# A change to a kernel

A Trainium2 kernel in raw Bass. Each change is traced through the code before it is run; then its result is given, and at the end why.

## The inputs

From the reference program:

~~~python
kernel_name = 'mk_conv_attn_hybrid_d2_conv_nhwc256_r2_70dcaf'
~~~

The reference program's inputs, by name, type and shape:

~~~text
x: float32 [32, 32, 32, 128]
L0_conv_Wq: float32 [128, 128]
L0_conv_bq: float32 [128]
L0_conv_Wk: float32 [128, 128]
L0_conv_bk: float32 [128]
L0_conv_Wv: float32 [128, 128]
L0_conv_bv: float32 [128]
L0_conv_Wo: float32 [128, 128]
L0_conv_bo: float32 [128]
L0_conv_logit_scale: float32 [8, 1, 1]
L0_conv_cpb_w1: float32 [256, 2]
L0_conv_cpb_b1: float32 [256]
L0_conv_cpb_w2: float32 [8, 256]
L1_attn_Wqkv: float32 [128, 384]
L1_attn_Wproj: float32 [128, 128]
L1_attn_bproj: float32 [128]
L1_ffn_gate_w: float32 [128, 8]
L1_ffn_gate_b: float32 [8]
L1_ffn_W1: float32 [8, 128, 256]
L1_ffn_b1: float32 [8, 256]
L1_ffn_W2: float32 [8, 256, 128]
L1_ffn_b2: float32 [8, 128]
~~~

## The kernel

This version passes the check below. Parts that the changes do not touch are left out, as marked.

~~~python
from contextlib import ExitStack
import concourse.bass as bass
import itertools
import numpy as np
from concourse import mybir
P = 128
IMAGES, SIDE, D = 32, 32, 128
TOKENS = SIDE * SIDE
TILES = TOKENS // P
ROWS = P // SIDE
HALF = TOKENS // 2
WS, SHIFT = 8, 4
WTOK = WS * WS
WINDOWS = TOKENS // WTOK
HA, DA = 8, 16
PAIRS = HA // 2
HB, DB = 4, 32
RG = 4
RADIUS = 32
E, HID = 8, 256
CH = HID // P
TOP = 2
GROUP = 4
FIRST_TILE = 2
# ... lines 25 to 31 stand in the diff
REGION = MOST + SLOTS
SPARE = E * SLOTS
BUFFER = E * REGION + SPARE
THRESHOLDS = MOST // SLOTS
MAX_TILES = TOP * MOST // SLOTS + E - 1
XSIDES = 3
# ... lines 38 to 47 stand in the diff
B1_AT = 2 * HID
B2_AT = B1_AT + CH
PACK_W = B2_AT + D
F32 = mybir.dt.float32
F32R = mybir.dt.float32r
BF16 = mybir.dt.bfloat16
I32 = mybir.dt.int32
U32 = mybir.dt.uint32
ALU = mybir.AluOpType
ACT = mybir.ActivationFunctionType
AX_X = mybir.AxisListType.X
EXP_LN_SET = "natural_log_exp_and_others"
GELU_SET = "gelu_and_others"
NORM_SHIFT = 20
LN2 = float(np.log(2.0))
NORM_CAP = 1e12
MASKED = -1e30
CONST = {}
def _columns():
    at = 0
    for name, width in (("identity", P), ("group_mean", P), ("head_ones", P), ("pair_mask", 2), ("earlier", P),
                        ("tri", E * E), ("mask_a", 4 * WTOK), ("mask_b", P), ("ones_a", DB), ("ones_b", DB),
                        ("thresholds", THRESHOLDS), ("tile_index", MAX_TILES), ("tile_rows", MAX_TILES),
# ... lines 71 to 75 left out
def shape_constants():
# ... lines 77 to 95 left out
    put("tile_index", rows(np.arange(MAX_TILES)))
    put("tile_rows", rows(SLOTS * np.arange(MAX_TILES)))
# ... lines 98 to 104 left out
    for bottom in range(2):
        for right in range(2):
            pair = win[3 * bottom, 2 * right:2 * right + 2]
            m = np.where(pair[:, :, None] != pair[:, None, :], -100.0, 0.0).reshape(P, WTOK)
# ... lines 109 to 116 left out
    table = tbl[::-1].T.astype(np.float32)
# ... lines 118 to 120 left out
    return c, table, unfold
def count(image, per, k):
    image, k = (image, k) if 0 <= image < IMAGES else ((0, 0) if image < 0 else (IMAGES, 0))
    v = image * per + k
    return v if v > 0 else None
class ExpertPair:
    def __init__(self, group, tiles, first):
        self.group, self.first = group, first
        self.members = [(m, first + m, k) for m, k in enumerate(tiles)]
        self.end = first + len(tiles)
def plan():
    group_of, last_image = [], []
    for g, size in enumerate(GROUPS):
        group_of += [g] * size
        last_image.append(len(group_of) - 1)
    pairs = []
    at = 0
    for g, size in enumerate(GROUPS):
        tiles = list(range(TOP * size * TOKENS // SLOTS + E - 1))
        for k in range(0, len(tiles), 2):
            pairs.append(ExpertPair(g, tiles[k:k + 2], at))
            at = pairs[-1].end
    last_tile = [max(p.end for p in pairs if p.group == g) for g in range(len(GROUPS))]
    slots, sums, ends, u, s = [], [], {}, 0, 0
    for i in range(PASSES):
        here = [None] * SLOTS_PER_PASS
        for n in range(SLOTS_PER_PASS):
            if u == len(pairs) or i >= PASSES - FREE_PASSES:
                continue
            ready = last_image[pairs[u].group] + 4
            if i > ready or (i == ready and n > 0):
                here[n] = u
                ends[pairs[u].group] = i
                u += 1
        slots.append(here)
        took = []
        while i < PASSES - FREE_PASSES and len(took) < (SUMS_PER_PASS if i >= TWO_SUMS_FROM else 1) and s < IMAGES:
            g = group_of[s]
            if u < len(pairs) and pairs[u].group <= g or ends.get(g, PASSES) >= i:
# ... lines 160 to 163 left out
    return group_of, last_image, pairs, last_tile, slots, sums, list(range(u, len(pairs))), s
def hybrid_kernel(nc, x, wq, bq, wk, bk, wv, bv, wo, bo, logit_scale, cpb_w1, cpb_b1, cpb_w2,
                  w_qkv, w_proj, b_proj, gate_w, gate_b, w_experts, consts, rel_table, unfold, out):
    scratch = nc.dram_tensor("rel_bias_scratch", [HA, REL * REL], F32)
    x_sorted = [nc.dram_tensor(f"x_sorted_{n}", [BUFFER, D], F32) for n in range(XSIDES)]
    y_sorted = [nc.dram_tensor(f"y_sorted_{n}", [BUFFER, D], F32) for n in range(YSIDES)]
    t2_kept = nc.dram_tensor("t2_kept", [IMAGES, P, TILES * D], F32)
# ... lines 171 to 174 left out
    group_of, last_image, pairs, last_tile, slots, sums, tail, first_tail_sum = plan()
    with ExitStack() as ctx:
        def sb(name, shape, dt=F32):
            return ctx.enter_context(nc.sbuf_tensor(name, shape, dt))
        def bank(name):
            return ctx.enter_context(nc.psum_tensor(name, [P, HALF], F32))
        def sem(name):
            return ctx.enter_context(nc.semaphore(name))
# ... lines 183 to 229 left out
        lg = sb("lg", [P, TILES, E])
        pr = sb("pr", [P, TILES, E])
        col_c = sb("col_c", [P, 3, TILES])
        cmp_c = [sb(f"cmp_c{n}", [P, TILES, E, E]) for n in range(2)]
        rank_c = sb("rank_c", [P, TILES, E])
        chosen16 = sb("chosen16", [P, TILES + 1, E], BF16)
        choice = sb("choice", [P, TOP, TILES, E])
        picked = sb("picked", [P, TOP, TILES, E])
        place = [sb(f"place{n}", [P, TILES + 1, E]) for n in range(2)]
        place_f = sb("place_f", [P, TOP * TILES])
        place_i = sb("place_i", [P, IMAGES, TOP * TILES], U32)
        weight = sb("weight", [P, IMAGES, TOP * TILES])
        seen = sb("seen", [1, E])
        over = sb("over", [1, E, THRESHOLDS])
        need_tiles = sb("need_tiles", [1, E])
        below = sb("below", [1, E, E])
        upto = sb("upto", [1, E])
        past = sb("past", [1, MAX_TILES, E])
        past_tiles = sb("past_tiles", [1, MAX_TILES, E])
        of_expert = sb("of_expert", [1, MAX_TILES])
# ... lines 250 to 256 stand in the diff
        xs_b += [flat[:, 0:SLOTS] for flat in qk_flat]
        wk_b += [flat[:, SLOTS:SLOTS + PACK_W] for flat in qk_flat]
        xe = sb("xe", [P, 2, SLOTS])
        hid = sb("hid", [P, 4, SLOTS])
        yo = sb("yo", [P, 2, SUB, D])
        yg = sb("yg", [P, 2, TOP * TILES, D])
        t2_back = sb("t2_back", [P, TILES, D])
        row_a, row_b, bo_s = (xe[:, 0, P * n:P * n + P] for n in range(3))
        row_rest = xe[:, 1, 0:2 * P].rearrange("p (n d) -> p n d", n=2)
        cw1_s = yo[0:2, 0, 0:HID // D, :].rearrange("p j d -> p (j d)")
        hid_s = hid[:, 0:2, 0:REL * REL]
        rel_s = hid[0:HA, 2, 0:REL * REL]
        tab_s = hid[0:2, 3, 0:REL * REL]
        yg_flat = yg[:, :, :, :].rearrange("p a j d -> p (a j d)")
        unf_s = yg_flat[0:WS, 0:HA * REL * WS].rearrange("p (y w) -> p y w", w=WS)
        fold_s = yg_flat[0:WS, 1024:1024 + WS * P]
        zero = t2_back[:, :, :].rearrange("p t d -> p (t d)")
        s_sb = [sb("s_sb_a", [P, HA, WTOK]), sb("s_sb_b", [P, HB, P])]
        mx_s = [sb("mx_a", [P, HA]), sb("mx_b", [P, HB])]
        p_sb = [sb("p_sb_a", [P, 4, P]), sb("p_sb_b", [P, 4, P])]
# ... lines 277 to 279 left out
        bank_m = ctx.enter_context(nc.psum_tensor("bank_m", [P, 2, HALF], F32))
        bank_to = ctx.enter_context(nc.psum_tensor("bank_to", [P, 2, HALF], F32))
        S = [bank_s[:, r, :] for r in range(RG)]
        T, O = bank_to[:, 0, :], bank_to[:, 1, :]
        means, spread = S[3][:, 0:2], S[3][:, 0:1]
        logits = S[2][:, 0:TILES * E]
        tail_banks = (bank_m[:, :, :], bank_s[:, 0:2, :], bank_s[:, 2:4, :], bank_to[:, :, :])
# ... lines 287 to 292 left out
        filled = [sem(f"filled_{n}") for n in range(YSIDES)]
# ... lines 294 to 318 left out
        y_out = [sem("y_out_0"), sem("y_out_1")]
# ... lines 320 to 322 left out
        def need(eng, s, image, per, kth):
            v = count(image, per, kth)
            if v is not None:
                eng.wait_ge(s, v)
        def need_half(eng, s, image, h, per, kth):
            if image >= IMAGES:
                eng.wait_ge(s, 2 * IMAGES * per)
            elif image >= 0 and (2 * image + 1 - h) * per + kth > 0:
                eng.wait_ge(s, (2 * image + 1 - h) * per + kth)
        def steps_done(eng, s, n):
            if n > 0:
                eng.wait_ge(s, min(n, IMAGES * TILES))
        def after(eng, s, v):
            if v > 0:
                eng.wait_ge(s, v)
        def on(image):
            return 0 <= image < IMAGES
        def tile_of(n):
            return n // TILES, (n % TILES + FIRST_TILE) % TILES
        def band_of(n):
            return n // TILES, (n % TILES + TILES // 2) % TILES
        def tiled(n):
            return 0 <= n < IMAGES * TILES
# ... lines 346 to 354 stand in the diff
        def buffer_of(q):
            if q < TAIL_FIRST:
                return q % 4, q // 4 + 1
            r = q - TAIL_FIRST
            b = 4 + r % 6 if r % 6 < 2 else (TAIL_FIRST + r % 6 - 2) % 4
            before = (TAIL_FIRST + 3 - b) // 4 if b < 4 else 0
            return b, before + r // 6 + 1
        tail_sums, late_sums, at = [[] for _ in tail], [], 0.0
        for c in range(first_tail_sum, IMAGES):
            at = max([at] + [n + 1 for n, u in enumerate(tail) if pairs[u].group == group_of[c]]) + PAIRS_PER_SUM
            (tail_sums[int(at)] if at < len(tail) else late_sums).append(c)
        block = ctx.enter_context(nc.Block())
        table_loads = [(tab_s, rel_table), (cw1_s, cpb_w1), (cb1_s[:], cpb_b1),
                       (cw2_s[:], cpb_w2.rearrange("(c p) n -> p c n", p=P)), (fold_s, unfold), (k[:], consts)]
        loads = [(wq_s[:], wq), (wk_s[:], wk), (wv_s[:], wv), (wo_s[:], wo),
                 (wqkv_s[:], w_qkv), (wp_s[:], w_proj), (gw_s[:], gate_w),
                 (cols[:, 0:1], bq), (cols[:, 1:2], bk), (cols[:, 2:3], bv), (cols[:, 3:4], logit_scale),
                 (row_b, b_proj.to_broadcast([P, P])), (bo_s, bo.to_broadcast([P, P])),
                 (gb_s[:], gate_b.to_broadcast([P, E]))]
# ... lines 374 to 380 stand in the diff
                eng.wait_ge(zeroed, 16 * (SPARE_DMAS + E * pair.group))
                zeros = x_sorted[side].ap()[E * REGION:E * REGION + SLOTS, :].rearrange("(p j) d -> p (j d)", p=P)
                for e in range(E):
                    row = eng.value_load(tiles[0:1, 2 * MAX_TILES + e:2 * MAX_TILES + e + 1],
                                        min_val=0, max_val=BUFFER - SLOTS)
                    rows = x_sorted[side].ap()[bass.ds(row, SLOTS), :].rearrange("(p j) d -> p (j d)", p=P)
                    eng.dma_start(rows, zeros).then_inc(zeroed, 16)
                eng.wait_ge(zeroed, 16 * (SPARE_DMAS + E * (pair.group + 1)))
            for m, q, kth in pair.members:
                b = buffer_of(q)[0]
                after(eng, yo_ready, q - (3 if q < TAIL_FIRST else 5))
                if b >= 4:
                    eng.wait_ge(s_ready[0], IMAGES * TILES)
                    eng.wait_ge(km_ready, IMAGES * TILES)
                row = eng.value_load(tiles[0:1, kth:kth + 1], min_val=0, max_val=BUFFER - SLOTS)
                expert = eng.value_load(tiles[0:1, MAX_TILES + kth:MAX_TILES + kth + 1], min_val=0, max_val=E - 1)
                rows = x_sorted[side].ap()[bass.ds(row, SLOTS), :].rearrange("(p j) d -> p (j d)", p=P)
                eng.dma_start(xs_b[b], rows).then_inc(tile_in[b], 16)
                weights = w_experts[bass.ds(expert, 1), :, :].rearrange("e p n -> (e p) n")
                eng.dma_start(wk_b[b], weights).then_inc(tile_in[b], 16)
        @block.sync
        def _(sp):
            for dst, src in table_loads:
                sp.dma_start(dst, src).then_inc(table_loaded, 16)
            def load_image(f):
                for r in range(ROWS):
                    for (p0, p1), (c0, c1) in col_pieces:
                        sp.dma_start(xin[SIDE * r + p0:SIDE * r + p1, :, :], x_rolled[f, r, c0:c1, :, :]).then_inc(x_in, 16)
            def load_residual(a, h):
                need_half(sp, ln_b, a - 1, h, LN_STEPS, 1)
                tiles = slice(4 * h, 4 * h + 4)
                for r in range(ROWS):
                    for (p0, p1), (c0, c1) in col_pieces:
                        sp.dma_start(x_res[SIDE * r + p0:SIDE * r + p1, tiles, :],
# ... lines 415 to 421 stand in the diff
                    sp.wait_ge(filled[side], 16 * FILLS)
                for m, q, kth in pair.members:
                    sp.wait_ge(yo_ready, q + 1)
                    row = sp.value_load(tiles[0:1, kth:kth + 1], min_val=0, max_val=BUFFER - SLOTS)
                    rows = y_sorted[side].ap()[bass.ds(row, SLOTS), :].rearrange("(p j) d -> p (j d)", p=P)
                    sp.dma_start(rows, yo[:, q % 2, :, :].rearrange("p j d -> p (j d)")).then_inc(y_out[q % 2], 16)
            def spill(c, h):
                need_half(sp, ln_c, c, h, LN_STEPS, 1)
                sp.dma_start(t2_kept.ap()[c, :, HALF * h:HALF * h + HALF],
                             t2[:, 4 * h:4 * h + 4, :].rearrange("p t d -> p (t d)")).then_inc(t2_out[h], 16)
            def bring_back(c):
                after(sp, summed, SUM_STEPS * c)
                for h in range(2):
                    sp.wait_ge(t2_out[h], 16 * (c + 1))
                if c == 0:
                    sp.wait_ge(zeroed, 16 * SPARE_DMAS)
                    for side in range(YSIDES):
                        sp.wait_ge(filled[side], 16 * FILLS)
                sp.dma_start(t2_back[:, :, :].rearrange("p t d -> p (t d)"), t2_kept.ap()[c, :, :]).then_inc(t2_in, 16)
            def store_image(c):
                sp.wait_ge(summed, SUM_STEPS * (c + 1))
                for r in range(ROWS):
                    for (p0, p1), (c0, c1) in col_pieces:
                        sp.dma_start(out_rolled[c, r, c0:c1, :, :],
                                     yg[SIDE * r + p0:SIDE * r + p1, c % 2, 0:TILES, :]).then_inc(stored[c % 2], 16)
            def fill(n):
                side, part = n // FILLS, n % FILLS
                rows = y_sorted[side].ap()[TOKENS * part:TOKENS * (part + 1), :].rearrange("(p j) d -> p (j d)", p=P)
                sp.dma_start(rows, zero).then_inc(filled[side], 16)
            load_image(0)
            for dst, src in loads:
                sp.dma_start(dst, src).then_inc(loaded, 16)
            sp.wait_ge(setup, RELS)
            sp.dma_start(scratch.ap(), rel_s).then_inc(bias_io, 16)
            sp.wait_ge(bias_io, 16)
            unfolded = bass.AP(scratch, 0, [[1, WS], [REL, HA * REL], [1, WS]])
            sp.dma_start(unf_s, unfolded).then_inc(bias_io, 16)
            sp.wait_ge(blank, 1)
            for side in range(XSIDES):
                for n in range(SPARE // TOKENS):
                    at = E * REGION + TOKENS * n
                    sp.dma_start(x_sorted[side].ap()[at:at + TOKENS, :].rearrange("(p j) d -> p (j d)", p=P),
# ... lines 464 to 476 stand in the diff
                    need(sp, xt_a_ready, f, 1, 1)
                    load_image(f + 1)
                if on(c):
                    spill(c, 1)
                for s in late:
                    store_image(s)
                if here[0] is not None:
                    store_pair(here[0])
                if first:
                    bring_back(first[0])
                if here[2] is not None:
                    load_pair(sp, here[2])
                if on(a):
# ... lines 490 to 498 stand in the diff
                if on(c):
                    spill(c, 0)
                if first:
                    store_image(first[0])
                if len(first) > 1:
                    bring_back(first[1])
            for s in sums[PASSES - 1][1:]:
                store_image(s)
            for u in tail[0:2]:
                load_pair(sp, u)
            bring_back(first_tail_sum)
            for n, u in enumerate(tail):
                store_pair(u)
                for c in tail_sums[n]:
                    bring_back(c + 1)
                    store_image(c)
            for c in late_sums:
                if c + 1 < IMAGES:
                    bring_back(c + 1)
                store_image(c)
            for n in range(2):
                sp.wait_ge(stored[n], 16 * IO_DMAS * IMAGES // 2)
        @block.tensor
        def _(pe):
            mm, tr = pe.matmul, pe.transpose
            pe.wait_ge(table_loaded, 16 * len(table_loads))
            for c in range(CH):
                last = mm(bank_m[:, c, 0:REL * REL], cw1_s[:, c * P:(c + 1) * P], tab_s, start=True, stop=True)
# ... lines 527 to 533 left out
            def unfold_table(rows):
                pe.wait_ge(bias_io, 32)
                for py in rows:
                    last = mm(bank_m[:, 0, :].rearrange("p (h n) -> p h n", h=HA), fold_s[:, py * P:py * P + P],
# ... lines 538 to 683 left out
            def window_values(tiles):
                for j, tile in enumerate(tiles):
# ... lines 686 to 704 left out
                    for ch in range(CH):
                        last = mm(banks[:, m, P * j:P * j + P], hid[:, CH * m + ch, P * j:P * j + P],
                                  w[:, HID + P * ch:HID + P * ch + P], start=(ch == 0), stop=(ch == CH - 1))
                last.then_inc(y_done, 1)
            def step(i, t):
                a, b, c, d, f = i, i - 1, i - 2, i - 3, i + 1
                n, nb = TILES * i + t, TILES * i + t - LAG
                into, mid, back = stage(i, t)
                def read_slots():
                    if into is not None:
                        after(pe, yo_ready, into.first)
                        for m, q, _ in into.members:
                            slots_in(q, bank_m[:, m, :])
                scores(i, t, n, nb)
                steps_done(pe, pt_copied[0], n)
                if tiled(nb - 1):
                    transposed_probs(1, nb - 1)
                if back is not None:
                    for m, q, _ in back.members:
                        expert_out(q, m, back.end, bank_m)
                if mid is not None:
# ... lines 726 to 733 stand in the diff
                if i < first_slots and tiled(n):
                    mm(bank_m[:, 0, :], ident, k[:, 0:HALF], start=True, stop=True)
                steps_done(pe, s_added[0], n + 1)
                steps_done(pe, s_added[1], nb + 1)
                if t == 0 and on(f):
                    image_in(f)
                if t == 2 and on(b):
                    banded(b, 1, 1, S[1], bk_ready)
                    banded(b, 1, 0, S[2], bq_ready)
                if t == 3 and on(b):
                    banded_values(b, 1, S[1])
                if t == 3 and on(c):
                    channel_major(ln_c, c, 1, xn_c[c % 2][:, 4:8, :], S[2], xt_c_ready)
                if t == 4 and on(d):
                    steps_done(pe, o_norm[0], n - 1)
                    steps_done(pe, o_norm[1], nb - 1)
                    places(d)
                if t == 4 and on(f):
                    queries_keys(f, 0)
                if t == 5 and on(f):
                    squared_norms(f, (2, 3))
# ... lines 755 to 776 left out
                    window_out(b, 0, S[0])
                if t == 4 and on(f):
                    queries_keys(f, 1)
                if t == 4 and i == -1:
                    unfold_table(range(0, WS // 2))
                if t == 5 and on(f):
                    squared_norms(f, (0, 1))
                if t == 5 and i == -1:
                    unfold_table(range(WS // 2, WS))
                if t == 6 and on(c):
                    banded_out(c, 0, S[1])
                if t == 7 and on(f):
                    window_values((6, 7))
                if t == 7 and on(a):
                    window_out(a, 1, S[3])
                steps_done(pe, o_norm[0], n - 1)
                steps_done(pe, o_norm[1], nb - 1)
                if t == 4:
                    need(pe, gate, d, GATE_STEPS, 16)
                if tiled(n - 1):
                    weighted_values_a(n - 1)
# ... lines 798 to 804 stand in the diff
            for i in range(-1, PASSES):
                for t in range(TILES):
                    step(i, t)
            if tail:
                need_half(pe, ln_b, IMAGES, 0, LN_STEPS, LN_STEPS)
                need(pe, gate, IMAGES, GATE_STEPS, GATE_STEPS)
                need(pe, o_norm[0], IMAGES, TILES, TILES)
                need(pe, o_norm[1], IMAGES, TILES, TILES)
                after(pe, yo_ready, TAIL_FIRST)
            for n in range(-1, len(tail)):
                banks = tail_banks[n % 4]
                if n >= 0:
                    pair = pairs[tail[n]]
                    for m, q, _ in pair.members:
                        hidden(q, m, pair.end, banks)
                if n + 1 < len(tail):
                    following = pairs[tail[n + 1]]
                    if n + 1 >= 4:
                        pe.wait_ge(yo_ready, pairs[tail[n - 3]].end)
                    for m, q, _ in following.members:
                        slots_in(q, tail_banks[(n + 1) % 4][:, m, :])
                if n >= 0:
                    for m, q, _ in pair.members:
                        expert_out(q, m, pair.end, banks)
        @block.scalar
        def _(act):
# ... lines 831 to 873 left out
            def window_values(f, kth, first, tiles, free):
                need(act, av_ready, f, 3, kth)
                need(act, o_ready[0], *free)
                for win in range(2):
                    src = S[0][WTOK * win:WTOK * win + WTOK, 0:P * tiles].rearrange("p (t j e c) -> p t j e c", t=tiles, j=PAIRS, e=2)
                    for side in range(2):
                        dst = v_a[WTOK * side:WTOK * side + WTOK, 2 * first:2 * first + 2 * tiles, :].rearrange(
                            "p (t w) (j e c) -> p t w j e c", w=2, j=PAIRS, e=2)
                        func(dst[:, :, win, :, side, :], src[:, :, :, side, :], ACT.Copy).then_inc(av_sb, 1)
# ... lines 883 to 910 left out
            def slots_copy(pair, banks):
                size = len(pair.members)
                act.wait_ge(tile_t, pair.end)
                after(act, z_ready, CH * pair.first)
                func(flat(xe[:, 0:size, :]), flat(banks[:, 0:size, :]), ACT.Copy).then_inc(xe_ready, size)
            def gelu(q, m, first, banks):
                w = wk_b[buffer_of(q)[0]]
                after(act, y_done, first)
                for ch in range(CH):
                    act.wait_ge(z_ready, CH * q + ch + 1)
                    func(hid[:, CH * m + ch, :], banks[:, ch, :], ACT.Gelu,
                         bias=w[:, B1_AT + ch:B1_AT + ch + 1]).then_inc(gelu_ready, 1)
            act.preload_act_table_set(EXP_LN_SET)
            act.wait_ge(ready, 3)
            def step(i, t):
                a, b, c, d, f = i, i - 1, i - 2, i - 3, i + 1
                n, nb = TILES * i + t, TILES * i + t - LAG
                into, mid, back = stage(i, t)
                mid_next = stage(i, t + 1)[1] if t + 1 < TILES else stage(i + 1, 0)[1]
                if tiled(nb - 1):
                    probs_copy(1, nb - 1)
                if mid is not None:
                    gelu(mid.first, 0, mid.first, bank_m)
                if t == 5 and on(f):
                    squares(f, 0)
                if mid is not None and len(mid.members) > 1:
# ... lines 937 to 944 stand in the diff
                    layer_rstd(ln_c, c, int(t == 2), mv_c, rs_c)
                if t == 3 and on(f):
                    group_rstd(f)
                if t == 2 and on(d):
                    need(act, gate, d, GATE_STEPS, 4)
                    func(pr[:, :, :], lg[:, :, :], ACT.Exp).then_inc(gate, 1)
                if t == 6 and on(f):
                    inverse_norms(f, 0)
                if t in (1, 4, 5, 6) and tiled(n):
                    probs(0, n)
                if t in (1, 5) and tiled(nb):
                    probs(1, nb)
                if t == 0 and on(f):
                    image_copy(f)
                if t == 2 and on(b):
                    banded_copy(b, 1, k_b, S[1], bk_ready, bk_sb, s_ready[1])
                if t == 3 and on(b):
                    banded_copy(b, 1, v_b, S[1], bv_ready, bv_sb, o_ready[1])
                if t == 4 and on(f):
                    queries_keys(f, 0)
                if t == 5 and on(f):
# ... lines 966 to 981 left out
                if t == 3 and on(c):
                    tokens_copy(c, 1)
                if t == 4 and on(f):
                    queries_keys(f, 1)
                if t == 5 and on(f):
                    log_norms(f, 0)
                if t == 6 and on(f):
                    window_values(f, 1, 2, 4, (a, TILES, 4))
                if t == 7 and on(b):
                    banded_copy(b, 0, k_b, S[2], bk_ready, bk_sb, s_ready[1])
                if t == 7 and on(f):
                    window_values(f, 2, 6, 2, (a, TILES, 6))
                if t == 0 and tiled(n):
                    probs(0, n)
                if t in (0, 2, 3, 6, 7) and tiled(nb):
                    probs(1, nb)
                if n > 0 and (tiled(n - 1) or tiled(nb - 1)):
                    inverse_sums(n - 1, nb - 1)
                if tiled(n):
                    probs_copy(0, n)
                if t == 4 and on(f):
# ... lines 1003 to 1009 stand in the diff
            for i in range(-1, PASSES):
                for t in range(TILES):
                    step(i, t)
            if tail:
                act.preload_act_table_set(GELU_SET)
            for n in range(-1, len(tail)):
                if n >= 0:
                    pair = pairs[tail[n]]
                    for m, q, _ in pair.members:
                        gelu(q, m, pair.first, tail_banks[n % 4])
                if n + 1 < len(tail):
                    slots_copy(pairs[tail[n + 1]], tail_banks[(n + 1) % 4])
                if n >= 0 and n + 2 < len(tail):
                    load_pair(act, tail[n + 2])
        @block.gpsimd
        def _(pool):
            pool.memset(v_a[:, :, :], 0.0).then_inc(setup_act, 1)
            pool.memset(zero, 0.0).then_inc(blank, 1)
            pool.wait_ge(ready, 3)
            def masked_keys(n, h):
                a, ta = tile_of(n)
# ... lines 1031 to 1042 left out
            def scatter(d, n):
                pool.wait_ge(gate, GATE_STEPS * (d + 1))
                if group_of[d] >= XSIDES:
                    pool.wait_ge(tile_t, last_tile[group_of[d] - XSIDES])
                pool.indirect_dma_start(out=x_sorted[group_of[d] % XSIDES].ap(),
                                        out_offset=bass.IndirectOffsetOnAxis(ap=place_i[:, d, n:n + 1], axis=0),
                                        in_=xn_c[d % 2][:, n % TILES, :], in_offset=None).then_inc(scattered, 16)
            def gather(c, n):
                done, side = last_tile[group_of[c]], group_of[c] % YSIDES
                if n == 0:
                    for k in range(2):
                        pool.wait_ge(y_out[k], 16 * ((done + 1 - k) // 2))
                    after(pool, stored[c % 2], 16 * IO_DMAS * (c // 2))
                pool.indirect_dma_start(out=yg[:, c % 2, n, :], out_offset=None, in_=y_sorted[side].ap(),
# ... lines 1057 to 1063 left out
            def step(i, t):
                d = i - 3
                n, nb = TILES * i + t, TILES * i + t - LAG
                now, before = sums[i] if i >= 0 else [], sums[i - 1] if i > 0 else []
                def share(lo, hi, k):
                    return range(lo + (hi - lo) * k // 4, lo + (hi - lo) * (k + 1) // 4)
                def moves(k):
                    if t >= 5 and on(d):
                        scatter(d, 4 * (t - 5) + k)
                        if i >= IMAGES:
                            apart()
                    if t == 0 and on(d - 1):
                        scatter(d - 1, 12 + k)
                        if i >= IMAGES:
                            apart()
                    first = (0, 4, 8, 12, 16) if len(now) == 1 else (0, 6, 12, 16, 16)
                    if now and 1 <= t <= 4:
                        for row in share(first[t - 1], first[t], k):
                            gather(now[0], row)
                            if i >= IMAGES:
                                apart()
                    first = (0, 6, 8, 10, 12)
                    if len(now) > 1 and t >= 4:
                        for row in share(first[t - 4], first[t - 3], k):
                            gather(now[1], row)
                            if i >= IMAGES:
                                apart()
                    if len(before) > 1 and t == 0:
                        for row in share(12, TOP * TILES, k):
                            gather(before[1], row)
                            if i >= IMAGES:
# ... lines 1095 to 1100 left out
                if tiled(nb):
                    below_max(1, nb)
                moves(1)
                for h in range(2):
                    if tiled(n + 1):
                        masked_keys(n + 1, h)
                moves(2)
                steps_done(pool, o_ready[1], nb)
                moves(3)
            for i in range(-1, PASSES):
                if i == IMAGES:
                    pool.wait_ge(xt_a_ready, IMAGES)
                for t in range(TILES):
                    step(i, t)
            for k in range(12, TOP * TILES):
                scatter(IMAGES - 1, k)
                apart()
            for c in sums[PASSES - 1][1:]:
                for k in range(12, TOP * TILES):
                    gather(c, k)
                    apart()
# ... lines 1122 to 1128 stand in the diff
            tt, ts, stt = dve.tensor_tensor, dve.tensor_scalar, dve.scalar_tensor_tensor
            dve.wait_ge(table_loaded, 16 * len(table_loads))
            dve.wait_ge(setup, 1)
            for c in range(CH):
                ts(hid_s[:, c, :], bank_m[:, c, 0:REL * REL], cb1_s[:, c:c + 1], 0.0, ALU.add, ALU.max).then_inc(setup, 1)
            dve.wait_ge(setup_act, 2)
            ts(rel_s, rel_s, 1.0, None, ALU.add).then_inc(setup, 1)
            dve.wait_ge(setup, RELS - 2)
            dve.reciprocal(rel_s, rel_s).then_inc(setup, 1)
            dve.wait_ge(setup, RELS - 1)
            ts(rel_s, rel_s, 16.0, None, ALU.mult).then_inc(setup, 1)
            dve.wait_ge(loaded, 16 * len(loads))
            ts(cols[:, 4:5], cols[:, 3:4], float(np.log(100.0)), None, ALU.min).then_inc(scale_capped, 1)
            dve.memset(eps5[:, 0:1], 1e-5)
            dve.memset(eps5[:, 1:2], 2.0 ** -64)
            dve.memset(eps5[:, 3:4], NORM_SHIFT * LN2 / 2)
            dve.wait_ge(scale_capped, 1)
            ts(eps5[:, 2:3], cols[:, 4:5], NORM_SHIFT * LN2 / 2, None, ALU.add)
            dve.wait_ge(setup_act, 3)
            ts(cols[:, 6:7], cols[:, 5:6], NORM_CAP, None, ALU.mult).then_inc(ready, 3)
            def output_rows():
# ... lines 1150 to 1173 left out
            def window_bias():
                dve.wait_ge(setup, UNFOLDED)
                for kind in range(4):
                    a = CONST["mask_a"][0] + kind * WTOK
                    last = tt(bias_a[:, kind, :, :], bank_m[:, 0, :].rearrange("p (h n) -> p h n", h=HA),
# ... lines 1179 to 1181 left out
            def residual(s, n, h, src, old, new, ready):
                need_half(dve, s, n - h, 1 - h, LN_STEPS, LN_STEPS)
                need_half(dve, ready, n, h, 1, 1)
                tiles = slice(4 * h, 4 * h + 4)
                tt(new[:, tiles, :].rearrange("p t d -> p (t d)"), src, old[:, tiles, :].rearrange("p t d -> p (t d)"),
# ... lines 1187 to 1242 left out
            def unit_vectors(f, n):
                need(dve, rn_ready, f, 2, 1 if n >= 2 else 2)
                cap = cols[:, 6:7] if n < 2 else NORM_CAP
                here = qk_a[f % 2][:, n, :]
                stt(here, sq_a[:, n, :], cap, here, ALU.min, ALU.mult).then_inc(qn_ready, 1)
# ... lines 1248 to 1287 left out
            def gate_places(d):
                g = group_of[d]
                if d == 0 or group_of[d - 1] != g:
# ... lines 1291 to 1294 left out
                tt(place[d % 2][:, :, :], O[:, 0:(TILES + 1) * E].rearrange("p (t e) -> p t e", e=E),
                   start.to_broadcast([P, TILES + 1, E]), ALU.add).then_inc(gate, 1)
            def gate_choices(d):
                def step(n):
                    need(dve, gate, d, GATE_STEPS, n)
                for n in range(TOP):
                    ts(choice[:, n, :, :], rank_c[:, :, :], float(n), None, ALU.is_equal).then_inc(gate, 1)
                step(18)
                tt(picked[:, :, :, :], choice[:, :, :, :], pr[:, None, :, :].to_broadcast([P, TOP, TILES, E]),
                   ALU.mult).then_inc(gate, 1)
                step(19)
                dve.tensor_reduce(weight[:, d, :].rearrange("p (n t) -> p n t", n=TOP), picked[:, :, :, :], AX_X,
                                  ALU.add).then_inc(gate, 1)
                step(20)
                tt(picked[:, :, :, :], choice[:, :, :, :], place[d % 2][:, None, 0:TILES, :].to_broadcast([P, TOP, TILES, E]),
                   ALU.mult).then_inc(gate, 1)
                step(21)
                dve.tensor_reduce(place_f[:, :].rearrange("p (n t) -> p n t", n=TOP), picked[:, :, :, :], AX_X,
                                  ALU.add).then_inc(gate, 1)
                step(22)
                dve.tensor_copy(place_i[:, d, :], place_f[:, :]).then_inc(gate, 1)
# ... lines 1316 to 1327 stand in the diff
                tt(over[:, :, :], const("thresholds", 1)[:, None, :].to_broadcast([1, E, THRESHOLDS]),
                   seen[:, :, None].to_broadcast([1, E, THRESHOLDS]), ALU.is_lt).then_inc(tabled, 1)
                step(3)
                dve.tensor_reduce(need_tiles[:, :], over[:, :, :], AX_X, ALU.add).then_inc(tabled, 1)
                step(4)
                tt(below[:, :, :], need_tiles[:, None, :].to_broadcast([1, E, E]),
                   const("upto", 1).rearrange("p (e f) -> p e f", e=E), ALU.mult).then_inc(tabled, 1)
                step(5)
                dve.tensor_reduce(upto[:, :], below[:, :, :], AX_X, ALU.add).then_inc(tabled, 1)
                step(6)
                shape = [1, MAX_TILES, E]
                tt(past[:, :, :], upto[:, None, :].to_broadcast(shape), const("tile_index", 1)[:, :, None].to_broadcast(shape),
                   ALU.is_le).then_inc(tabled, 1)
                step(7)
                tt(past_tiles[:, :, :], past[:, :, :], need_tiles[:, None, :].to_broadcast(shape), ALU.mult).then_inc(tabled, 1)
                dve.tensor_reduce(of_expert[:, :], past[:, :, :], AX_X, ALU.add).then_inc(tabled, 1)
                step(8)
                dve.tensor_reduce(skipped[:, :], past_tiles[:, :, :], AX_X, ALU.add).then_inc(tabled, 1)
                step(9)
                stt(in_region[:, :], of_expert[:, :], float(REGION), const("tile_rows", 1), ALU.mult, ALU.add).then_inc(tabled, 1)
                step(11)
                stt(from_row[:, :], skipped[:, :], -float(SLOTS), in_region[:, :], ALU.mult, ALU.add).then_inc(tabled, 1)
                step(12)
                dve.tensor_copy(here[:, 0:MAX_TILES], from_row[:, :]).then_inc(tabled, 1)
                ts(here[:, MAX_TILES:2 * MAX_TILES], of_expert[:, :], float(E - 1), None, ALU.min).then_inc(tabled, 1)
            def slots_back(q, m, banks):
                w = wk_b[buffer_of(q)[0]]
                dve.wait_ge(y_done, q + 1)
                after(dve, y_out[q % 2], 16 * (q // 2))
# ... lines 1357 to 1397 left out
            def step(i, t):
                a, b, c, d, f = i, i - 1, i - 2, i - 3, i + 1
                n, nb = TILES * i + t, TILES * i + t - LAG
                into, mid, back = stage(i, t)
# ... lines 1402 to 1419 left out
                if back is not None:
                    for m, q, _ in back.members:
                        slots_back(q, m, bank_m)
# ... lines 1423 to 1459 left out
                if t == 4:
                    if on(b):
                        layer_norm_stats(ln_b, b, 0, t1[b % 2], st_b, mv_b)
                    if on(d):
                        gate_choices(d)
                        if last_image[group_of[d]] == d:
                            tile_table(group_of[d], d)
# ... lines 1467 to 1508 left out
def kernel(x, L0_conv_Wq, L0_conv_bq, L0_conv_Wk, L0_conv_bk, L0_conv_Wv, L0_conv_bv, L0_conv_Wo, L0_conv_bo,
# ... lines 1510 to 1532 left out
    args.append(nc.dram_tensor("out_0_dram", (IMAGES, SIDE, SIDE, D), F32, kind="ExternalOutput").ap())
    hybrid_kernel(nc, *args)
    return run_bass_kernel_spmd(nc, [feeds], core_ids=[0]).results[0]["out_0_dram"]
~~~

## The check

Each version is built for the chip and then run in the instruction-level simulator with its race detector on. The run must end, and the outputs must be finite and agree with the reference within bounds. A version can fail by a data race, a semaphore race, a deadlock, NaN or inf, wrong values, a read of memory that it has not written, or a refusal by the build. The simulator fills memory that was never written with NaN and refuses most reads of bytes that still belong to an earlier tile. The race detector takes semaphore waits and drains, with what follows from them, as order. Queue order serves between TensorE's matmuls and transposes, except in the row-tile case below; on another engine it does not order a compute instruction's write after an earlier compute instruction's read, whatever the distance. It also counts as data races, when nothing orders them, two engines on one PSUM bank and 32-partition quadrant, reads included; two matmuls from different row tiles of one tiling mode into one bank and quadrant; and two Pool instructions in which different Q7 cores both read or both write the same 16 partitions, the cores being counted from each operand's start partition. A wait on an engine's compute instruction covers its earlier compute instructions. Most reads of SBUF or PSUM bytes last written under another tensor's name are refused, padding included.

## Change 1, to the kernel above

~~~diff
--- before.py
+++ after.py
@@ -25,7 +25,7 @@
 LAG = 12
 PASSES = IMAGES + 3
 REL = 2 * WS - 1
-GROUPS = (7, 7, 6, 5, 5, 2)
+GROUPS = (7, 7, 6, 5, 4, 3)
 SLOTS = 512
 SUB = SLOTS // P
 MOST = max(GROUPS) * TOKENS
@@ -38,10 +38,12 @@
 PAUSE = 4
 FREE_PASSES = 1
 YSIDES = 3
+UNPAUSED = 5
+TABLES = 3
 SPARE_DMAS = XSIDES * SPARE // TOKENS
 FILLS = BUFFER // TOKENS
 FILLS_PER_PASS = 12
-SLOTS_PER_PASS = 3
+SLOTS_PER_PASS = 4
 SUMS_PER_PASS = 2
 TWO_SUMS_FROM = 29
 PAIRS_PER_SUM = 2.0
@@ -250,7 +252,7 @@
         skipped = sb("skipped", [1, MAX_TILES])
         in_region = sb("in_region", [1, MAX_TILES])
         from_row = sb("from_row", [1, MAX_TILES])
-        table = [sb(f"table{n}", [1, 2 * MAX_TILES + E], I32) for n in range(2)]
+        table = [sb(f"table{n}", [1, 2 * MAX_TILES + E], I32) for n in range(TABLES)]
         qk_flat = [qk[:, :, :].rearrange("p a n -> p (a n)") for qk in qk_a]
         xs_b = [sb(f"xs{n}", [P, SUB, D])[:, :, :].rearrange("p j d -> p (j d)") for n in range(4)]
         wk_b = [sb(f"wk_e{n}", [P, PACK_W])[:, :] for n in range(4)]
@@ -346,9 +348,9 @@
         def stage(i, t):
             def slot(j, n):
                 return pairs[slots[j][n]] if 0 <= j < PASSES and slots[j][n] is not None else None
-            into = slot(i, 0) if t == 1 else slot(i, 1) if t == 3 else slot(i, 2) if t == 6 else None
-            mid = slot(i, 0) if t == 2 else slot(i, 1) if t == 4 else slot(i, 2) if t == 7 else None
-            back = slot(i, 0) if t == 3 else slot(i, 1) if t == 5 else slot(i - 1, 2) if t == 0 else None
+            into = slot(i, (t - 1) // 2) if t % 2 == 1 else None
+            mid = slot(i - 1, 3) if t == 0 else slot(i, t // 2 - 1) if t % 2 == 0 else None
+            back = slot(i - 1, 3) if t == 1 else slot(i, (t - 3) // 2) if t % 2 == 1 else None
             return into, mid, back
         first_slots = min(i for i, here in enumerate(slots) if here != [None] * SLOTS_PER_PASS)
         TAIL_FIRST = pairs[tail[0]].first if tail else pairs[-1].end
@@ -374,7 +376,7 @@
         RELS, UNFOLDED, BIASED, SPLIT = 7, 8, 9, 17
         def load_pair(eng, u):
             pair = pairs[u]
-            side, tiles = pair.group % XSIDES, table[pair.group % 2]
+            side, tiles = pair.group % XSIDES, table[pair.group % TABLES]
             if u == 0 or pairs[u - 1].group != pair.group:
                 eng.wait_ge(tabled, TABLE_STEPS * (pair.group + 1))
                 eng.wait_ge(scattered, 16 * TOP * TILES * (last_image[pair.group] + 1))
@@ -415,7 +417,7 @@
                                      x_rolled[a, r, c0:c1, tiles, :]).then_inc(xr_in[h], 16)
             def store_pair(u):
                 pair = pairs[u]
-                side, tiles = pair.group % YSIDES, table[pair.group % 2]
+                side, tiles = pair.group % YSIDES, table[pair.group % TABLES]
                 if pair.group >= YSIDES:
                     sp.wait_ge(summed, SUM_STEPS * (last_image[pair.group - YSIDES] + 1))
                 else:
@@ -464,13 +466,14 @@
                                  zero).then_inc(zeroed, 16)
             for i in range(-1, PASSES):
                 a, b, c, f = i, i - 1, i - 2, i + 1
-                before, here = slots[i - 1] if i > 0 else [None] * 3, slots[i] if i >= 0 else [None] * 3
+                none = [None] * SLOTS_PER_PASS
+                before, here = slots[i - 1] if i > 0 else none, slots[i] if i >= 0 else none
                 first = sums[i] if i >= 0 else []
                 late = sums[i - 1][1:] if i > 0 else []
                 if on(a):
                     load_residual(a, 1)
-                if before[2] is not None:
-                    store_pair(before[2])
+                if before[3] is not None:
+                    store_pair(before[3])
                 if here[1] is not None:
                     load_pair(sp, here[1])
                 if on(f + 1):
@@ -490,9 +493,13 @@
                     load_residual(a, 0)
                 if here[1] is not None:
                     store_pair(here[1])
+                if here[3] is not None:
+                    load_pair(sp, here[3])
                 if i >= 0:
                     for n in range(FILLS_PER_PASS * i, min(FILLS_PER_PASS * (i + 1), YSIDES * FILLS)):
                         fill(n)
+                if here[2] is not None:
+                    store_pair(here[2])
                 following = slots[i + 1][0] if i + 1 < PASSES else None
                 if following is not None:
                     load_pair(sp, following)
@@ -726,8 +733,6 @@
                     hidden(mid.first, 0, mid.end, bank_m)
                 if mid is not None and len(mid.members) > 1:
                     hidden(mid.first + 1, 1, mid.end, bank_m)
-                if t == 6:
-                    read_slots()
                 if n == 0:
                     pe.wait_ge(rows_split, SPLIT)
                     pe.wait_ge(setup, BIASED)
@@ -798,7 +803,7 @@
                 steps_done(pe, pt_copied[1], nb)
                 if tiled(nb - 1):
                     weighted_values_b(nb - 1)
-                if t in (1, 3):
+                if t % 2 == 1:
                     read_slots()
                 if tiled(n):
                     transposed_probs(0, n)
@@ -937,8 +942,6 @@
                     gelu(mid.first + 1, 1, mid.first, bank_m)
                 if mid is not None:
                     act.preload_act_table_set(EXP_LN_SET)
-                if t == 6 and into is not None:
-                    slots_copy(into, bank_m)
                 if t == 5 and on(b):
                     layer_rstd(ln_b, b, 0, mv_b, rs_b)
                 if t in (2, 7) and on(c):
@@ -1003,7 +1006,7 @@
                     squares(f, 1)
                 if t == 0 and on(b):
                     layer_rstd(ln_b, b, 1, mv_b, rs_b)
-                if t in (1, 3) and into is not None:
+                if t % 2 == 1 and into is not None:
                     slots_copy(into, bank_m)
                 if mid_next is not None:
                     act.preload_act_table_set(GELU_SET)
@@ -1122,7 +1125,7 @@
             for c in range(first_tail_sum, IMAGES):
                 for k in range(TOP * TILES):
                     gather(c, k)
-                    if group_of[c] < len(GROUPS) - 1:
+                    if c < IMAGES - UNPAUSED:
                         apart()
         @block.vector
         def _(dve):
@@ -1316,12 +1319,12 @@
             def tile_table(g, c):
                 def step(n):
                     dve.wait_ge(tabled, TABLE_STEPS * g + n)
-                here = table[g % 2]
+                here = table[g % TABLES]
                 total = place[c % 2][0:1, TILES, :]
                 need(dve, gate, c, GATE_STEPS, 16)
-                if g >= 2:
+                if g >= TABLES:
                     for n in range(2):
-                        dve.wait_ge(y_out[n], 16 * ((last_tile[g - 2] + 1 - n) // 2))
+                        dve.wait_ge(y_out[n], 16 * ((last_tile[g - TABLES] + 1 - n) // 2))
                 tt(seen[:, :], total, const("base", 1), ALU.subtract).then_inc(tabled, 1)
                 dve.tensor_copy(here[:, 2 * MAX_TILES:], total).then_inc(tabled, 1)
                 step(2)
~~~

### Trace

1. Hunks in order.
 - `GROUPS` becomes (7, 7, 6, 5, 4, 3).
 - `UNPAUSED = 5`, `TABLES = 3`, `SLOTS_PER_PASS = 4`.
 - `table` gets a third int32 tensor.
 - `stage` is rewritten: into at odd t, mid at even t, back at odd t (bank_m, xe, hid, yo).
 - `load_pair`, `store_pair`, `tile_table` index `table` by `% TABLES`.
 - The SP pass stores `before[3]`, loads `here[3]`, stores `here[2]`.
 - PE loses the t == 6 `read_slots`, and its late one runs at each odd t. ACT does the same with `slots_copy`.
 - Pool's tail pauses only for `c < IMAGES - UNPAUSED`.

2. Sizes. The groups sum to 32. MOST = 7168, REGION = 7680, BUFFER = 65536, FILLS = 64 and MAX_TILES = 28 + 7 = 35, all as before. Tiles per group are 4·size + 7: 35, 35, 31, 27, 23, 19, in all 170. Pairs are 18, 18, 16, 14, 12, 10, in all 88. The new table adds 78·4 = 312 bytes per partition; most allocations are left out, and the growth is small.

3. `plan` by hand. PASSES = 35, and slots are used up to i = 33. The last images are 6, 13, 19, 24, 28, 31, so ready is 10, 17, 23, 28, 32, 35.
 - Group 0: one pair at 10, four each at 11 to 14, one at 15; end 15.
 - Group 1: one at 17, four each at 18 to 21, one at 22; end 22.
 - Group 2: one at 23, twelve at 24 to 26, three at 27; end 27.
 - Group 3: one at 28, twelve at 29 to 31, one at 32; end 32.
 - Group 4: slot 0 of pass 32 is taken and n > 0 is barred there, so four pairs at 33. The tail is pairs 70 to 87, 18 pairs, with TAIL_FIRST = 128 + 8 = 136.
 No finished group ends in slot 3.

4. Sums. Images 0 to 6 go in passes 16 to 22 and 7 to 12 in 23 to 28; then [13,14], [15,16], [17,18], [19], [20,21] in 29 to 33. `first_tail_sum` is 22, as far as the printed half of that loop shows. The earlier first sum raises a question about `bring_back(0)`, which waits `filled` for all sides: are all 192 fills issued on SP before it? With 12 a pass, passes 0 to 15 issue exactly 192, and pass 16 holds the `bring_back`. Nothing is to spare, but `ends.get(g, PASSES) >= i` bars pass 15. The zeros in `t2_back` are therefore overwritten only after every fill has completed.

5. `stage`. Into is slot 0, 1, 2, 3 at t = 1, 3, 5, 7. Mid is slot 0, 1, 2 at t = 2, 4, 6, and slot 3 at t = 0 of the next pass. Back is slot 0, 1, 2 at t = 3, 5, 7, and slot 3 at t = 1 of the next pass. At i = -1 the guard `0 <= j < PASSES` returns None. The last slot 3 (pass 33) finishes at pass 34, t = 1, before `after(pe, yo_ready, TAIL_FIRST)`. ACT's `mid_next` at t = 7 reads `stage(i + 1, 0)[1]`, which is slot(i, 3), so the Gelu table is active for the t = 0 gelu.

6. bank_m at odd t: does the new pair's `slots_in` overwrite an undrained result? PE issues `expert_out`, then later `read_slots`, which holds `after(pe, yo_ready, into.first)`. For pair 2 (first = 4) it waits yo_ready 4, so DVE has read pair 1 out. From pass 0 on, no other pass-time user of bank_m is visible except the matmul under `i < first_slots`, which stops before pass 10. The Trainium skill makes two engines on one PSUM bank and quadrant an error; the `yo_ready` wait keeps DVE and PE apart here.

7. xe and hid. `slots_copy` waits `z_ready, CH * pair.first`, so the earlier pair's hidden matmuls have read xe. `gelu` waits `y_done, first` before rewriting hid. Neither depends on t.

8. Deadlock through SP, a middle pass such as 19. The order is: load_residual(a,1); store before[3]; load here[1]; load_image; spill(c,1); late stores; store here[0]; bring_back; load here[2]; load_residual(a,0); store here[1]; load here[3]; fills; store here[2]; load following; spill(c,0); store_image(first[0]); a second bring_back if the pass has two sums.
 - A load of tile q waits yo_ready q − 3, that is, the pair two earlier. here[1] needs before[3] (t = 1) and is used at t = 3. here[2] needs here[0] (t = 3), used at t = 5. here[3] needs here[1] (t = 5), used at t = 7. following needs here[2] (t = 7), used at t = 1.
 - `slots_back` waits `y_out[q % 2], 16 * (q // 2)`, the store of tile q − 2. Back at t = 7 needs here[1] stored; before that SP passes `load_residual(a, 0)`, whose ln_b step is DVE's t == 3 residual add. Back at t = 1 needs here[2] stored, issued ahead of the following load.
 Each wait points to an earlier step.

9. Could a late `store_image` (passes 30 to 34) hold up load here[2], now wanted at t = 5? DVE's sum lines are left out. Already before the change, `slots_back` of here[1] at t = 5 needed here[0]'s store, which stands behind the same late store. So that sum had to come before DVE's t = 5 `slots_back`, and PE's new read does not ask for it earlier.

10. Tables. `tile_table(3)` writes table[0] in pass 27 after y_out for last_tile[0] = 35: 16·18 and 16·17. Those stores follow all of SP's value_loads of group 0. table[2] is first written for g = 2, with no older reader; g = 5 waits for group 2. Writer and both readers use the same modulus. In the tail ACT loads group 4 pairs without its own `tabled` wait, but yo_ready q − 5 follows DVE's table writes and the `zeroed` wait through tile_in.

11. Side reuse. Group 3 stores wait summed for 7 images (finished around pass 22), group 4 for 14 (29 or 30), group 5 for 20 (32 or 33). Scatter of images 29 to 31 from pass 32 waits tile_t of group 2, done in 27. Gathers at pass 23 wait y_out of group 1, whose last pair is stored in pass 22.

12. Tail. With TAIL_FIRST = 136, r = 2 takes buffer 0, last used by q = 132, and the load waits yo_ready 133. r = 3 waits 134 for q = 133. From r = 6 each buffer comes back after six tiles, and yo_ready q − 5 covers it. Sums 22 to 28 land at n = 2, 4, 6, 10, 12, 14, 16, the rest late. Each group 4 sum comes after tail pair 7 is stored.

13. Pauses. `apart` is defined in lines left out. Gathers 27 to 31 now go without it, as gathers in passes before IMAGES already do. Their order rests on `y_out` and `stored[c % 2]` in `gather`, which stay.

14. Weighing. No fault was found. The riskiest new access is the transposed read into bank_m and xe at each odd t, closed by `after(pe, yo_ready, into.first)`. The first `bring_back`, with no fill to spare, comes next. What risk remains lies in the unseen DVE order and the definition of `apart`. The forecast is a pass.

Verdict before the run: it passes the check (chance of passing: 82 in 100).

### Result

The version deadlocked.

~~~text
DeadlockException: Deadlock detected!
simulate(): machine quiescent with 8 timeline(s) still parked — deadlock:
  Core 0: SP waits for an instruction of its own.
  Core 0: SP is stuck at I-2437 (DMACopy, kernel.py:442): filled_2 (Sem111) is 832 and must be >= 1024. SP I-2447 (DMACopy, kernel.py:452) would add 16, but comes 9 instructions after this wait, on the same engine; 11 more instructions would add to it.
  Core 0: PE is stuck at I-18775 (EventSemaphore, just before kernel.py:624): s_added_a (Sem144) is 127 and must be >= 128. DVE I-52821 (TensorTensor, kernel.py:1379) would add 1, but comes 2 instructions after I-52817, where DVE is stuck; 128 more instructions would add to it.
  Core 0: ACT is stuck at I-35298 (EventSemaphore, just before kernel.py:895): bq_ready (Sem135) is 29 and must be >= 30. PE I-18776 (Matmult, kernel.py:624) would add 1, but comes 1 instruction after I-18775, where PE is stuck; 34 more instructions would add to it.
  Core 0: DVE is stuck at I-52817 (TensorTensor, kernel.py:1372): t2_in (Sem164) is 0 and must be >= 16. SP I-2437 (DMACopy, kernel.py:442) would add 16, but SP is stuck at it; 31 more instructions would add to it.
  Core 0: PL is stuck at I-43534 (TensorTensor, kernel.py:1045): s_max_a (Sem146) is 127 and must be >= 128. DVE I-52825 (TensorReduce, kernel.py:1386) would add 1, but comes 4 instructions after I-52817, where DVE is stuck; 128 more instructions would add to it.
~~~

## Trying a fix

SP waits in `bring_back(0)` for `filled_2` at 1024 but holds 832: 128 + 52 = 180 fills, the yield of passes 0 to 14 at `FILLS_PER_PASS = 12`. DVE waits for `t2_in`, which that DMA would raise; PE, ACT and Pool wait behind DVE. `plan` lets slots with n > 0 start in pass `ready`. With `SLOTS_PER_PASS = 4`, group 0's 18 pairs go 3 in pass 10, 12 in 11 to 13, 3 in 14. Image 0 is therefore summed in pass 15, whose `bring_back` stands ahead of that pass's fills. Three slots ended in pass 16. All 192 fills must be issued by pass 14: 13 a pass gives 195. Dropping the `filled` wait would expose the zeros; delaying the sum would undo the gain.

~~~diff
--- before.py
+++ after.py
@@ -43,5 +43,5 @@
 SPARE_DMAS = XSIDES * SPARE // TOKENS
 FILLS = BUFFER // TOKENS
-FILLS_PER_PASS = 12
+FILLS_PER_PASS = 13
 SLOTS_PER_PASS = 4
 SUMS_PER_PASS = 2
~~~

Passes 0 to 14 now issue all 192 fills; `min` caps the count, so each `filled` semaphore ends at 1024 before `bring_back(0)`. No memory is added. Recounted, groups end in passes 14, 21, 27 and 31, the tail has 15 pairs with `TAIL_FIRST` 142, and its buffer waits still cover reuse. The later passes, tail and unpaused gathers remain untested, with left-out DVE lines and `apart` the main risk. A pass is likelier than not. Chance of passing: 80 in 100.

The patched version passed the check.

The run fits the recounted order: with room for 195 fills by pass 14, the check passes. The patch cures the fault and gives up no part of the change. Passes 0 to 13 carry 13 fills each and pass 14 the last ten, three fewer than it could. "All 192 fills must be issued by pass 14" is too strict: fills moved ahead of `bring_back` within pass 15 would serve too. "Delaying the sum would undo the gain" also says too much: a first sum in pass 16 would still come a pass earlier than before the change. The patched version was not run on a chip.

## Why change 1 failed

The deciding rule comes from the code and the message: an engine's queue cannot pass a wait whose increments it issues later.

Before the change, group 0 was first summed in pass 17, and the last fill went out in pass 15, so SP had issued every fill before it reached `bring_back(0)`.

A chip would hang too (not run); the Trainium skill's page on debugging hangs lists unsatisfiable semaphore waits as a cause.

The trace in hindsight. Step 3 went wrong: "one pair at 10, four each at 11 to 14, one at 15; end 15", and later "n > 0 is barred". It reads `(i == ready and n > 0)` backwards; slot 0 is the one barred. Step 4 then asked the right question and closed it one pass late: "bars pass 15" holds only if the end is 15 or later. Trying the printed condition for n = 0 and n = 1 shows the slip.

The misreading spoils further numbers. Groups 1 and 3 end in passes 21 and 31, not 22 and 32; group 2's end of 27 stands, though its split is three in 23 and one in 27. Group 4 gets three pairs in pass 32 and four in 33, so the tail is 15 pairs (73 to 87), `TAIL_FIRST` is 142 and not 136, and `first_tail_sum` comes to 24 and not 22. Step 4's list of sums is wrong too: images 0 to 6 go in passes 15 to 21, 7 to 13 in 22 to 28, and 14 to 23 two a pass in 29 to 33. The tail figures in step 12 and the sum and gather passes in step 11 fall with these. Step 8 walks a middle pass, where `bring_back` has no `filled` wait; it does not walk pass 15, where `if c == 0:` brings that wait in and it points to a later step.

To carry over. When a change packs a static schedule tighter, evaluate its admission condition slot by slot, then recount whether every increment that a queue waits for, and that must come from that same queue, is issued ahead of the wait, above all where the margin is one pass.
